# A change to a kernel

A Trainium2 kernel in raw Bass. Each change is traced through the code before it is run; then its result is given, and at the end why.

## The inputs

From the reference program:

~~~python
kernel_name = 'mk_adaln_d2_jaxref_r8_ba14d4'
~~~

The reference program's inputs, by name, type and shape:

~~~text
L0_attn_x: float32 [32, 256, 128]
L0_attn_Wq: float32 [128, 128]
L0_attn_Wk: float32 [128, 128]
L0_attn_Wv: float32 [128, 128]
L0_attn_Wo: float32 [128, 128]
L0_attn_ln_g: float32 [128]
L0_attn_ln_b: float32 [128]
L0_attn_head_scales: float32 [8]
L0_attn_head_dirs: float32 [8, 3]
L0_ffn_gate_w: bfloat16 [32, 128]
L0_ffn_bias: float32 [32]
L0_ffn_W1: bfloat16 [32, 128, 64]
L0_ffn_W3: bfloat16 [32, 128, 64]
L0_ffn_W2: bfloat16 [32, 64, 128]
L0_ffn_sw1: bfloat16 [64, 128]
L0_ffn_sw3: bfloat16 [64, 128]
L0_ffn_sw2: bfloat16 [128, 64]
L0_c: float32 [32, 128]
L0_wmod: float32 [128, 768]
L1_attn_Wk: float32 [128, 128]
L1_attn_bk: float32 [128]
L1_attn_Wq: float32 [128, 128]
L1_attn_bq: float32 [128]
L1_attn_Wv: float32 [128, 128]
L1_attn_bv: float32 [128]
L1_attn_Wbeta: float32 [16, 128]
L1_attn_bbeta: float32 [16]
L1_attn_conv_k: float32 [128, 4]
L1_attn_conv_q: float32 [128, 4]
L1_attn_conv_v: float32 [128, 4]
L1_attn_rms_w: float32 [8]
L1_attn_Wout: float32 [128, 128]
L1_attn_bout: float32 [128]
L1_ffn_norm_scale: float32 [128]
L1_ffn_w_router: float32 [8, 128]
L1_ffn_w_up: float32 [8, 704, 128]
L1_ffn_w_down: float32 [8, 128, 352]
L1_c: float32 [32, 128]
L1_wmod: float32 [128, 768]
~~~

## The kernel

This version passes the check below. Parts that the changes do not touch are left out, as marked.

~~~python
from contextlib import ExitStack
import numpy as np
import concourse.bass as bass
from concourse import mybir
F32 = mybir.dt.float32
BF16 = mybir.dt.bfloat16
U32 = mybir.dt.uint32
ALU = mybir.AluOpType
ACT = mybir.ActivationFunctionType
AX = mybir.AxisListType
B, T, D = 32, 256, 128
N = B * T
LN_EPS = 1e-5
RMS_EPS = 1e-6
CH = 512
# ... lines 16 to 26 left out
E1, HID, K1 = 8, 352, 2
# ... lines 28 to 30 left out
def constants():
# ... lines 32 to 68 left out
    b["ident_bf"] = np.eye(128)
# ... lines 70 to 85 left out
class Scope(ExitStack):
# ... lines 87 to 89 left out
    def sb(self, name, shape, dt=F32):
        return self.enter_context(self.nc.sbuf_tensor(f"{self.name}_{name}", shape, dt))
    def ps(self, name, shape=(128, 512), dt=F32):
        return self.enter_context(self.nc.psum_tensor(f"{self.name}_{name}", list(shape), dt))
# ... lines 94 to 104 left out
def setup_phase(nc, dram, g):
    with Scope(nc, "setup") as s:
# ... lines 107 to 111 left out
        tab_f = s.sb("tab_f", g.tab_bf.shape)
        ps = s.ps("mod", (128, 2, 6, B))
        k = s.sems("tables_in tab_bf weights_in silu_done mod_done mod_read raw_gates abs_done sign_done sign_scaled")
# ... lines 115 to 137 left out
        def _(dve):
            dve.wait_ge(k.tables_in, 32)
            nc.vector.tensor_copy(g.tab_bf[:, :], tab_f[:, :]).then_inc(k.tab_bf, 1)
# ... lines 141 to 183 left out
    SIDE = PAR * TILES
    LAST = NCH // PAR - 1
# ... lines 186 to 207 left out
        both = range(PAR)
# ... lines 209 to 387 left out
def attention_phase(nc, dram, g):
    with Scope(nc, "attn") as s:
# ... lines 390 to 436 left out
        def _(pe):
# ... lines 438 to 465 left out
            def scores(b, par, gr):
                pe.wait_ge(by_group[gr].q_diag, b + 1)
                pe.wait_ge(k.k_ready, b + 1)
                for bank in range(BANKS):
                    pe.wait_ge(by_bank[bank].att_exp, GROUPS * b + gr)
                    here = [n for n, (at, _, _) in KEYS_AT.items() if at == bank]
                    for n in here[1::2]:
                        _, c, size = KEYS_AT[n]
                        pair = score[bank][:, c - size:c + size].rearrange("p (n j) -> p n j", n=2)
                        nc.tensor.matmul(pair[:, :, size - 2 * SLOT:size], g.t("ident_bf"),
                                         g.t("mask_pair").rearrange("p (n j) -> p n j", n=2),
                                         start=n == here[1], stop=False, skip_group_check=True)
                    for n in here:
                        _, c, size = KEYS_AT[n]
                        seen = SLOT * (n + 1) if n in TRIMMED else size
                        last = nc.tensor.matmul(score[bank][:, c:c + seen], q_diag[:, gr, n], kk[:, par, 0:seen],
                                                start=False, stop=n == here[-1], skip_group_check=True)
                    last.then_inc(by_bank[bank].scored, 1)
# ... lines 484 to 516 left out
        def _(act):
# ... lines 518 to 529 left out
            def att_exps(b, gr):
                act.wait_ge(by_group[gr].att_turned, b)
                for bank in range(BANKS):
                    act.wait_ge(by_bank[bank].max_read, GROUPS * b + gr + 1)
                    for n, (at, c, size) in KEYS_AT.items():
                        if at == bank:
                            last = nc.scalar.activation(p_att[:, gr, ROW_OFF[n]:ROW_OFF[n + 1]],
                                                        score[at][:, c:c + SLOT * (n + 1)], ACT.Exp, bias=mx[:, gr, n:n + 1])
                    last.then_inc(by_bank[bank].att_exp, 1)
# ... lines 539 to 561 left out
        def _(dve):
# ... lines 563 to 602 left out
            def read_max(b, gr):
                for bank in range(BANKS):
                    dve.wait_ge(by_bank[bank].scored, GROUPS * b + gr + 1)
                    for at, c, size, n in ((0, 0, 256, 6), (1, 0, 192, 4), (1, 384, 64, 0), (2, 0, 128, 2)):
                        if at == bank:
                            last = nc.vector.tensor_reduce(mx[:, gr, n:n + 2], score[at][:, c:c + 2 * size]
                                                           .rearrange("p (n j) -> p n j", n=2), AX.X, ALU.max, negate=True)
                    last.then_inc(by_bank[bank].max_read, 1)
            def by_key(kind, gr):
                return turned[:, kind, gr, 0:KB * T].rearrange("p (j q) -> p j q", q=T)
            def turn_att(b, gr):
                for bank in range(BANKS):
                    dve.wait_ge(by_bank[bank].att_exp, GROUPS * b + gr + 1)
# ... lines 616 to 680 left out
        def _(pool):
# ... lines 682 to 695 left out
            def add_turned(b, par):
# ... lines 697 to 702 left out
                if b > 1:
                    for bank in range(BANKS):
                        pool.wait_ge(by_bank[bank].scored, GROUPS * (b - 1))
# ... lines 706 to 712 left out
            def spread_queries(b, par):
                pool.wait_ge(k.q_ready, b + 1)
                for gr in range(GROUPS):
                    if b > 0:
                        for bank in range(BANKS):
                            pool.wait_ge(by_bank[bank].scored, GROUPS * (b - 1) + gr + 1)
# ... lines 719 to 755 left out
    def __call__(self, ins, wait=True):
# ... lines 757 to 765 left out
def route_phase(nc, dram, g):
    SIDE = PAR * TILES
    CHOICES = SIDE * K0
    LAST = NCH // PAR - 1
# ... lines 770 to 772 left out
    with Scope(nc, "route") as s:
# ... lines 774 to 777 left out
        before = s.sb("before", [128, 128], BF16)
# ... lines 779 to 808 left out
        mid = s.ps("mid", (128, PAR * CH))
        var = s.ps("var", (128, PAR * CH))
        logits, counts, slots_ps = s.ps("logits"), s.ps("counts"), s.ps("slots_ps")
        c = s.sems("w_in zeroed consts cleared zero_out centered squared var var_turned v guess newton inv unit modulated"
                   " logits turned score rows_read route mask placed counted owned slot spread off by_slot slots_added"
# ... lines 814 to 843 left out
        def _(pe):
            pe.wait_ge(c.consts, 5)
            nc.tensor.matmul(slots_ps[:, 0:3 * E0], zero_bf[:, :], zero_bf[:, 0:3 * E0], start=True, stop=False)
            def center(i):
                pe.wait_ge(c.unit, i)
                for par in range(PAR):
                    last = nc.tensor.matmul(mid[:, half(par)], g.t("center"), g.xT[:, chunk(i, par)], start=True, stop=True)
# ... lines 851 to 857 left out
            def score_and_turn(i):
                pe.wait_ge(c.modulated, i + 1)
                pe.wait_ge(c.score, i)
                for j in range(SIDE):
                    last = nc.tensor.matmul(logits[:, j * E0:(j + 1) * E0], g.xnT[:, tile(i, j)], gate_wf[:, :], start=True, stop=True)
                last.then_inc(c.logits, 1)
# ... lines 864 to 866 left out
            def count(i):
# ... lines 868 to 872 left out
                nc.tensor.matmul(counts[:, 0:WIDTH], before[:, :], flat, start=True, stop=False)
                for d in range(1, SIDE + 1):
                    last = nc.tensor.matmul(counts[:, d * E0:WIDTH], ones[:, :], flat[:, 0:WIDTH - d * E0],
# ... lines 876 to 890 left out
            for i in range(0, LAST + 1):
                count(i)
# ... lines 893 to 904 left out
        def _(act):
            def squares(i):
                act.wait_ge(c.centered, i + 1)
                act.wait_ge(c.var, i)
                nc.scalar.activation(sq[:, :], mid[:, :], ACT.Square).then_inc(c.squared, 1)
# ... lines 910 to 916 left out
            def scores(i):
                act.wait_ge(c.logits, i + 1)
                if i > 1:
                    act.wait_ge(c.route, STEPS * (i - 1))
                nc.scalar.activation(score[:, i % 2].rearrange("p j e -> p (j e)"), logits[:, 0:SIDE * E0], ACT.Sigmoid)\
# ... lines 922 to 972 left out
        def _(dve):
# ... lines 974 to 977 left out
            nc.vector.tensor_copy(before[:, :], g.t("before")).then_inc(c.consts, 1)
# ... lines 979 to 983 left out
            def norm(i):
# ... lines 985 to 1003 left out
                nc.vector.tensor_tensor(unit[:, :], mid[:, :], inv[:, :], ALU.mult).then_inc(c.unit, 1)
            def choose(i):
# ... lines 1006 to 1026 left out
                with nc.allow_low_precision(reason="sums of one-hot rows are 0 or 1"):
# ... lines 1028 to 1038 left out
            def rank(i):
                dve.wait_ge(c.mask, i + 1)
                nc.vector.tensor_tensor(place[:, :, :], counts[:, 0:SIDE * E0].rearrange("p (j e) -> p j e", e=E0),
                                        base[:, None, :].to_broadcast([128, SIDE, E0]), ALU.add).then_inc(c.placed, 1)
                dve.wait_ge(c.placed, i + 1)
                nc.vector.tensor_tensor(base[:, :], base[:, :], counts[:, SIDE * E0:WIDTH], ALU.add).then_inc(c.counted, 1)
# ... lines 1045 to 1077 left out
    LAST = E0 // PAR - 1
# ... lines 1079 to 1236 left out
def project_phase(nc, dram, g):
# ... lines 1238 to 1241 left out
    SIDE = PAR * TILES
    with Scope(nc, "proj") as s:
# ... lines 1244 to 1268 left out
        sums = s.ps("sums", (128, 512))
# ... lines 1270 to 1276 left out
        LAST = NCH // PAR - 1
        cols = lambda i, par: bass.ds(i * (PAR * CH) + par * CH, CH)
        both = range(PAR)
# ... lines 1280 to 1321 left out
        def _(pe):
# ... lines 1323 to 1369 left out
            def sum_squares(i, n):
                if n == 0 and i > 0:
                    pe.wait_ge(c.own, i)
                for par in both:
                    pe.wait_ge((k[par].sq0, k[par].sq1)[n], i + 1)
                    for r in range(TILES):
                        first = n * SUMS + par * TILES + r
                        last = nc.tensor.matmul(sums[:, first:first + SUMS - PAR * TILES + 1:PAR * TILES], sq[:, par, 128 * r:128 * r + 128],
# ... lines 1378 to 1517 left out
        def _(dve):
# ... lines 1519 to 1555 left out
            def roots(run, norm, lengths):
# ... lines 1557 to 1564 left out
                if lengths is not None:
# ... lines 1566 to 1570 left out
                    nc.vector.tensor_scalar(root_v[:, SIDE:], sums[:, 0:2 * SUMS], 1e-30, None, ALU.max).then_inc(c.own, 1)
# ... lines 1572 to 1679 left out
def delta_phase(nc, dram, g):
# ... lines 1681 to 1685 left out
    QUAD = 4
# ... lines 1687 to 1692 left out
    with Scope(nc, "delta") as s:
        W = s.sb("W", [128, RING, DH1, B])
        sW = s.sb("sW", [128, RING, COLS])
        A = s.sb("A", [128, 8, COLS])
# ... lines 1697 to 1708 left out
        def by_batch(x, first, count):
            return x[:, :].rearrange("p (b t) -> p b t", t=T)[:, :, bass.ds(first, count)]
        def by_token(x, first, count):
            return by_batch(x, first, count).rearrange("p b t -> p t b")
# ... lines 1713 to 1923 left out
        def _(pool):
# ... lines 1925 to 1931 left out
            def body(i):
                for t in range(BODY):
                    step = BODY * i + t
                    pool.wait_ge(k.scaled, step + 1)
                    if late(i, step):
                        pool.wait_ge(k.A, step)
                    if late(i, (step - t % 4) // 4 if isinstance(i, int) else 1) and t % 4 == 0:
                        pool.wait_ge(k.m3, 4 * i + t // 4)
                    nc.gpsimd.tensor_tensor(A[:, t % 8], A[:, (t - 1) % 8], sW[:, t % RING], ALU.add).then_inc(k.A, 1)
                    if t % QUAD == QUAD - 1:
                        quad = 4 * i + t // QUAD
                        pool.wait_ge(k.A, step + 1)
                        if late(i, quad - 1):
                            pool.wait_ge(k.out_made, quad - 1)
                        if quad % 2 == 0:
                            pool.wait_ge(k.q_rows, quad // 2 + 1)
                        first = t // QUAD % 2 * QUAD
                        sums = A[:, first:first + QUAD].rearrange("p t (d b) -> p t d b", d=DH1)
                        query = q_rows[:, quad // 2 % 2, first:first + QUAD][:, :, None, :].to_broadcast([128, QUAD, DH1, B])
                        nc.gpsimd.tensor_tensor(m3[:, t // QUAD % 2], sums, query, ALU.mult).then_inc(k.m3, 1)
            bodies(pool, body)
def mix_phase(nc, dram, g):
    I32 = mybir.dt.int32
    HEADS = H1
    SIDE = PAR * TILES
    ROOT = Rstd.STEPS
    RMS, NORM, HEAD = slice(0, SIDE), slice(SIDE, 2 * SIDE), slice(2 * SIDE, 2 * SIDE + SIDE * HEADS)
    ROUTE = 17
    MASKED = 14
    FAR = -3.0e38
    LAST = NCH // PAR - 1
    PIECES = 4
    FLIGHT = 3
    with Scope(nc, "mix") as s:
        w_out = s.sb("w_out", [128, D])
        router = s.sb("router", [128, E1])
        per_channel = s.sb("per_channel", [128, 3])
        sq = s.sb("sq", [128, 2, PAR, CH])
        stats = s.sb("stats", [128, SIDE, 6])
        moments = s.sb("moments", [128, SIDE, 2])
        root_v = s.sb("root_v", [128, HEAD.stop])
        root_y = s.sb("root_y", [128, 2, HEAD.stop])
        root_t = s.sb("root_t", [128, HEAD.stop])
        shift = s.sb("shift", [128, 2, SIDE])
        inv_t = s.sb("inv_t", [128, 128])
        pick = s.sb("pick", [128, SIDE, 128])
        on = s.sb("on", [128, PAR, CH])
        mixed = s.sb("mixed", [128, PAR, CH])
        unit = s.sb("unit", [128, PAR, TILES, D])
        h4 = s.sb("h4", [128, PAR, CH])
        rows = s.sb("rows", [128, 2, PAR, TILES, K1, ROW1])
        ids = s.sb("ids", [128, N // 128, K1], U32)
        slot = s.sb("slot", [128, N // 128 * K1], U32)
        fill = s.sb("fill", [128, 2 * E1, ROW1])
        fill_id = s.sb("fill_id", [128, 2 * E1])
        filled_to = s.sb("filled_to", [128, E1], I32)
        ints = s.sb("ints", [128, E1], I32)
        used = s.sb("used", [128, E1])
        ends = s.sb("ends", [128, E1])
        jump = s.sb("jump", [128, E1])
        past = s.sb("past", [128, TILES1, E1])
        of_tile = s.sb("of_tile", [128, TILES1])
        first_row = s.sb("first_row", [128, TILES1])
        before = s.sb("before", [128, 128], BF16)
        ones = s.sb("ones", [128, 128], BF16)
        score = s.sb("score", [128, SIDE, E1])
        from_end = s.sb("from_end", [128, E1])
        best = s.sb("best", [128, SIDE, K1])
        tied = s.sb("tied", [128, SIDE, E1])
        first = s.sb("first", [128, SIDE])
        rest = s.sb("rest", [128, SIDE, E1])
        onehot = s.sb("onehot", [128, SIDE, K1, E1])
        mask = s.sb("mask", [128, SIDE + 1, E1], BF16)
        less = s.sb("less", [128, SIDE, E1 + K1])
        ex = s.sb("ex", [128, SIDE, E1 + K1])
        total = s.sb("total", [128, SIDE])
        place = s.sb("place", [128, SIDE, E1])
        own = s.sb("own", [128, SIDE, K1, E1])
        place_of = s.sb("place_of", [128, SIDE, K1])
        base = s.sb("base", [128, E1])
        mid = [s.ps(f"mid{par}") for par in range(PAR)]
        front = [s.ps(f"front{par}") for par in range(PAR)]
        rowt = [s.ps(f"rowt{par}") for par in range(PAR)]
# ... lines 2015 to 2021 stand in the diff
        k = [s.sems("sq0 wide on out_made mixed x_added by_token unit by_channel modulated sq2 turned rows_read skipped",
                    par) for par in range(PAR)]
        sent = list(s.sems("sent0 sent1 sent2").values())
        block = s.block()
        cols = lambda i, par: bass.ds(i * (PAR * CH) + par * CH, CH)
        both = range(PAR)
        def sent_by(count, n):
            return (count - n + FLIGHT - 1) // FLIGHT
        @block.sync
        def _(sp):
            for dst, name in ((w_out[:, :], "w1_out"), (router[:, :], "router"), (per_channel[:, :], "cols1")):
                sp.dma_start(dst, dram[name]).then_inc(c.w_in, 16)
            sp.dma_start(g.keptT[:, 0:PAR * CH], g.x_kept[:, 0:PAR * CH]).then_inc(c.x_first, 16)
            sp.dma_start(g.keptT[:, PAR * CH:N], g.x_kept[:, PAR * CH:N]).then_inc(c.x_rest, 16)
            sp.dma_start(g.w_up[:, :, :], dram["w_up"]).then_inc(c.up_in, 16)
            sp.dma_start(g.w_down[:, :, :], dram["w_down"].rearrange("h e p d -> h (e p) d")).then_inc(c.down_in, 16)
            sp.wait_ge(c.filled, 2)
            sp.dma_start(g.rows1[E1 * CAP1:E1 * CAP1 + E1 * 128, :].rearrange("(e p) w -> p e w", p=128), fill[:, E1:2 * E1, :])\
                .then_inc(c.spare_in, 16)
            sp.wait_ge(c.region, 1)
            for e in range(E1):
                end = nc.sync.value_load(filled_to[0:1, e:e + 1], min_val=0, max_val=E1 * CAP1)
                sp.dma_start(g.rows1[bass.ds(end, 128), :], fill[:, e, :]).then_inc(c.fills_in, 16)
            sp.wait_ge(c.down_in, 16)
            sp.wait_ge(c.spare_in, 16)
            sp.wait_ge(c.fills_in, 16 * E1)
        @block.tensor
        def _(pe):
            def sum_heads(i):
                if i > 0:
                    pe.wait_ge(c.heads_read, i)
                if i > 3:
                    pe.wait_ge(c.sums_read, i - 3)
                for par in both:
                    pe.wait_ge(k[par].sq0, i + 1)
                    for r in range(TILES):
                        first = par * TILES + r
                        last = nc.tensor.matmul(head_sums[:, first:first + 128 - SIDE + 1:SIDE], sq[:, 0, par, 128 * r:128 * r + 128],
                                                g.t("same_head")[:, 0:128:DH1], start=True, stop=True)
                last.then_inc(c.heads, 1)
            def narrow(i):
                pe.wait_ge(c.newton, ROOT * (i + 1))
                if i > 0:
                    pe.wait_ge(c.narrow_out, i)
                    pe.wait_ge(k[0].mixed, i)
                nc.tensor.transpose(narrow_ps, root_y[:, i % 2, HEAD], g.t("ident")).then_inc(c.narrow, 1)
            def widen(i):
                pe.wait_ge(c.narrow_out, i + 1)
                for par in both:
                    if i > 0:
                        pe.wait_ge(k[par].mixed, i)
                    for r in range(TILES):
                        last = nc.tensor.matmul(mid[par][:, 128 * r:128 * r + 128], pick[:, par * TILES + r, :], inv_t[:, :],
                                                start=True, stop=True)
                    last.then_inc(k[par].wide, 1)
            def project_out(i, par):
                pe.wait_ge(k[par].on, i + 1)
                nc.tensor.matmul(mid[par][:, :], w_out[:, :], on[:, par, :], start=True, stop=True).then_inc(k[par].out_made, 1)
            def back(i):
                for par in both:
                    pe.wait_ge(k[par].x_added, i + 1)
                    if i > 0:
                        pe.wait_ge(k[par].modulated, i)
                    x = g.keptT[:, cols(i, par)]
                    for r in range(TILES):
                        last = nc.tensor.transpose(front[par][:, 128 * r:128 * r + 128], x[:, 128 * r:128 * r + 128], g.t("ident"))
                    last.then_inc(k[par].by_token, 1)
            def channels(i, par):
                pe.wait_ge(k[par].unit, i + 1)
                for r in range(TILES):
                    last = nc.tensor.transpose(front[par][:, 128 * r:128 * r + 128], unit[:, par, r, :], g.t("ident"))
                last.then_inc(k[par].by_channel, 1)
            def router_and_rows(i):
                if i > 0:
                    pe.wait_ge(c.counted, i)
                for par in both:
                    pe.wait_ge(k[par].modulated, i + 1)
                    if i > 0:
                        pe.wait_ge(k[par].rows_read, i)
                    for r in range(TILES):
                        j = par * TILES + r
                        h = h4[:, par, 128 * r:128 * r + 128]
                        nc.tensor.transpose(rowt[par][:, 128 * r:128 * r + 128], h, g.t("ident"))
                        last = nc.tensor.matmul(logits[:, j * E1:(j + 1) * E1], h, router[:, :], start=True, stop=True)
                    last.then_inc(k[par].turned, 1)
            def sum_rows(i):
                if i > 0:
                    pe.wait_ge(c.sums_read, i)
                for par in both:
                    pe.wait_ge(k[par].sq2, i + 1)
                    for r in range(TILES):
                        j = par * TILES + r
                        last = nc.tensor.matmul(row_sums[:, j:j + 1], sq[:, 1, par, 128 * r:128 * r + 128],
                                                g.t("ones")[:, 0:1], start=True, stop=True)
                last.then_inc(c.row_sums, 1)
            def count(i):
                pe.wait_ge(c.route, ROUTE * i + MASKED)
                if i > 0:
                    pe.wait_ge(c.placed, i)
                    pe.wait_ge(c.counted, i)
                flat = mask[:, :, :].rearrange("p j e -> p (j e)")
                WIDTH = (SIDE + 1) * E1
                nc.tensor.matmul(counts, before[:, :], flat, start=True, stop=False)
                for d in range(1, SIDE + 1):
# ... lines 2126 to 2139 stand in the diff
                if b == 1:
                    count(b - 1)
                for par in both:
                    if b + 1 <= LAST:
                        project_out(b + 1, par)
                    if 0 <= b <= LAST:
                        channels(b, par)
# ... lines 2147 to 2154 stand in the diff
                    router_and_rows(b)
        @block.scalar
        def _(act):
            def head_squares(i):
                if i > 0:
                    act.wait_ge(c.heads, i)
                for par in both:
                    nc.scalar.activation(sq[:, 0, par, :], g.vT[:, cols(i, par)], ACT.Square).then_inc(k[par].sq0, 1)
            def narrow(i):
                act.wait_ge(c.narrow, i + 1)
                if i > 0:
                    for par in both:
                        act.wait_ge(k[par].wide, i)
                nc.scalar.activation(inv_t[:, :], narrow_ps, ACT.Copy).then_inc(c.narrow_out, 1)
            def norm(i):
                act.wait_ge(c.shift, i + 1)
                for par in both:
                    act.wait_ge(k[par].by_token, i + 1)
                    if i > 0:
                        act.wait_ge(k[par].by_channel, i)
                    for r in range(TILES):
                        j = par * TILES + r
                        last = nc.scalar.activation(unit[:, par, r, :], front[par][:, 128 * r:128 * r + 128], ACT.Identity,
                                                    scale=root_y[:, i % 2, SIDE + j:SIDE + j + 1],
                                                    bias=shift[:, i % 2, j:j + 1])
                    last.then_inc(k[par].unit, 1)
            def add_bias(i, par):
                act.wait_ge(k[par].out_made, i + 1)
                if i > 0:
                    act.wait_ge(k[par].x_added, i)
                nc.scalar.activation(mixed[:, par, :], mid[par][:, :], ACT.Identity, bias=per_channel[:, 1:2])\
                    .then_inc(k[par].mixed, 1)
            def modulate(i, par):
                act.wait_ge(k[par].by_channel, i + 1)
                if i > 0:
                    act.wait_ge(k[par].turned, i)
                    act.wait_ge(k[par].skipped, i)
                for j in range(BPC):
                    b = i * (PAR * BPC) + par * BPC + j
                    last = nc.scalar.activation(h4[:, par, j * T:(j + 1) * T], front[par][:, j * T:(j + 1) * T],
                                                ACT.Identity, scale=g.mod[:, 1, 4, bass.ds(b, 1)],
                                                bias=g.mod[:, 1, 3, bass.ds(b, 1)])
                last.then_inc(k[par].modulated, 1)
            def square(i):
                if i > 0:
                    act.wait_ge(c.row_sums, i)
                for par in both:
                    act.wait_ge(k[par].modulated, i + 1)
                    nc.scalar.activation(sq[:, 1, par, :], h4[:, par, :], ACT.Square).then_inc(k[par].sq2, 1)
            def copy_rows(i, par):
                if par == 0:
                    act.wait_ge(c.newton, ROOT * (i + 4))
                act.wait_ge(k[par].turned, i + 1)
                if i > 1:
                    for n, done in enumerate(sent):
                        act.wait_ge(done, 16 * sent_by((i - 1) * SIDE * K1, n))
                for r in range(TILES):
                    j = par * TILES + r
                    last = nc.scalar.activation(rows[:, i % 2, par, r, :, 0:D],
                                                rowt[par][:, None, 128 * r:128 * r + 128].to_broadcast([128, K1, D]),
                                                ACT.Copy, scale=root_y[:, (i + 1) % 2, j:j + 1])
                last.then_inc(k[par].rows_read, 1)
            def exps(i):
                act.wait_ge(c.route, ROUTE * i + MASKED)
                nc.scalar.activation(ex[:, :, :], less[:, :, :], ACT.Exp).then_inc(c.exp, 1)
            def scale_up(n):
                if n == 0:
                    act.wait_ge(c.up_in, 16)
                some = g.w_up[:, n * (2 * E1 // PIECES):(n + 1) * (2 * E1 // PIECES), :]
                nc.scalar.activation(some, some, ACT.Copy, scale=per_channel[:, 2:3]).then_inc(c.up_scaled, 1)
            head_squares(0)
            head_squares(1)
            head_squares(2)
            act.wait_ge(c.w_in, 48)
            for b in range(-1, LAST + 2):
                if b + 1 <= LAST:
                    narrow(b + 1)
                if 0 <= b <= LAST:
                    norm(b)
                if b >= 1:
# ... lines 2235 to 2253 left out
        def _(dve):
            nc.vector.tensor_copy(before[:, :], g.t("before")).then_inc(c.consts, 1)
# ... lines 2256 to 2260 left out
            def roots(run, heads, norm, rms):
# ... lines 2262 to 2274 left out
                if heads is not None:
                    dve.wait_ge(c.heads, heads + 1)
                    nc.vector.tensor_scalar(root_v[:, HEAD], head_sums, 1.0 / DH1, RMS_EPS, ALU.mult, ALU.add)\
                        .then_inc(c.heads_read, 1)
                    dve.wait_ge(c.heads_read, heads + 1)
# ... lines 2280 to 2295 left out
            def scale_heads(i):
                for par in both:
# ... lines 2298 to 2300 left out
                    nc.vector.tensor_tensor(on[:, par, :], mid[par][:, :], g.vT[:, cols(i, par)], ALU.mult).then_inc(k[par].on, 1)
            def add_mixed(i):
                dve.wait_ge(c.x_first if i == 0 else c.x_rest, 16)
                for par in both:
                    dve.wait_ge(k[par].mixed, i + 1)
                    for j in range(BPC):
                        b = i * (PAR * BPC) + par * BPC + j
                        x = g.keptT[:, bass.ds(b * T, T)]
                        last = nc.vector.scalar_tensor_tensor(x, mixed[:, par, j * T:(j + 1) * T],
# ... lines 2310 to 2331 left out
            def choose(i):
# ... lines 2333 to 2335 left out
                nc.vector.tensor_tensor(score[:, :, :], logits.rearrange("p (j e) -> p j e", e=E1),
# ... lines 2337 to 2359 left out
                with nc.allow_low_precision(reason="sums of one-hot rows are 0 or 1"):
                    then(nc.vector.tensor_tensor(mask[:, 0:SIDE, :], onehot[:, :, 0, :], onehot[:, :, 1, :], ALU.add), wait=False)
                return then
            def rank(i):
# ... lines 2364 to 2366 left out
                nc.vector.tensor_tensor(place[:, :, :], counts[:, 0:SIDE * E1].rearrange("p (j e) -> p j e", e=E1),
                                        base[:, None, :].to_broadcast([128, SIDE, E1]), ALU.add).then_inc(c.placed, 1)
                dve.wait_ge(c.placed, i + 1)
                nc.vector.tensor_tensor(base[:, :], base[:, :], counts[:, SIDE * E1:(SIDE + 1) * E1], ALU.add).then_inc(c.counted, 1)
# ... lines 2371 to 2609 left out
def combine_phase(nc, dram, g, out):
    DEEP = 4
    with Scope(nc, "comb") as s:
        rows = s.sb("rows", [128, DEEP, K1, TILES, D])
        mixed = s.sb("mixed", [128, 2, TILES, D])
# ... lines 2615 to 2618 left out
        k = s.sems("mixed turned y back copied")
# ... lines 2620 to 2626 left out
        def _(sp):
            for c in range(NCH):
                if c >= DEEP:
                    sp.wait_ge(k.mixed, c - DEEP + 1)
# ... lines 2631 to 2633 left out
        def _(pe):
            def turn(c):
                pe.wait_ge(k.mixed, c + 1)
                if c > 1:
                    pe.wait_ge(k.y, c - 1)
                for r in range(TILES):
                    last = nc.tensor.transpose(by_channel[c % 2][:, 128 * r:128 * r + 128], mixed[:, c % 2, r, :], g.t("ident"))
# ... lines 2641 to 2666 left out
        def _(dve):
            def add(c):
# ... lines 2669 to 2671 left out
                nc.vector.tensor_tensor(mixed[:, c % 2], rows[:, c % DEEP, 0], rows[:, c % DEEP, 1], ALU.add).then_inc(k.mixed, 1)
# ... lines 2673 to 2732 left out
def build(nc, dram, out):
# ... lines 2734 to 2736 left out
    with ExitStack() as ctx:
        g = Shared()
        g.tab = ctx.enter_context(nc.sbuf_tensor("tables_sb", [128, nf], F32))
        g.tab_bf = ctx.enter_context(nc.sbuf_tensor("tables_bf_sb", [128, nb], BF16))
        def t(name):
            if name in cols:
                return g.tab[:, cols[name][0]:cols[name][1]]
            return g.tab_bf[:, cols_bf[name][0]:cols_bf[name][1]]
# ... lines 2745 to 2784 left out
~~~

## The check

Each version is built for the chip and then run in the instruction-level simulator with its race detector on. The run must end, and the outputs must be finite and agree with the reference within bounds. A version can fail by a data race, a semaphore race, a deadlock, NaN or inf, wrong values, a read of memory that it has not written, or a refusal by the build. The simulator fills memory that was never written with NaN and refuses most reads of bytes that still belong to an earlier tile. The race detector takes semaphore waits and drains, with what follows from them, as order. Queue order serves between TensorE's matmuls and transposes, except in the row-tile case below; on another engine it does not order a compute instruction's write after an earlier compute instruction's read, whatever the distance. It also counts as data races, when nothing orders them, two engines on one PSUM bank and 32-partition quadrant, reads included; two matmuls from different row tiles of one tiling mode into one bank and quadrant; and two Pool instructions in which different Q7 cores both read or both write the same 16 partitions, the cores being counted from each operand's start partition. A wait on an engine's compute instruction covers its earlier compute instructions. Most reads of SBUF or PSUM bytes last written under another tensor's name are refused, padding included.

## Change 1, to the kernel above

~~~diff
--- before.py
+++ after.py
@@ -2015,7 +2015,7 @@
         small = s.ps("small")
         sums = s.ps("sums")
         head_sums, narrow_ps, row_sums = sums[:, 0:128], mid[0][:, 0:128], sums[:, 256:256 + SIDE]
-        logits, counts = small[:, 0:SIDE * E1], small[:, SIDE * E1:(2 * SIDE + 1) * E1]
+        logits, counts, spare = small[:, 0:SIDE * E1], small[:, SIDE * E1:(2 * SIDE + 1) * E1], small[:, 256:512]
         c = s.sems("w_in w_ready x_first x_rest up_in up_scaled down_in consts picks region filled spare_in fills_in table ids_made"
                    " heads heads_read row_sums sums_read norm_v guess newton shift stats moments narrow narrow_out"
                    " logits scored route mask placed counted owned ranked exp named slots")
@@ -2126,14 +2126,20 @@
                     last = nc.tensor.matmul(counts[:, d * E1:WIDTH], ones[:, :], flat[:, 0:WIDTH - d * E1],
                                             start=False, stop=d == SIDE)
                 last.then_inc(c.mask, 1)
+            def keep_warm(count):
+                for _ in range(count):
+                    nc.tensor.matmul(spare, g.t("ident_bf"), g.tab_bf[:, 0:256], start=True, stop=True)
             sum_heads(0)
             sum_heads(1)
             for b in range(-1, LAST + 2):
                 if b + 1 <= LAST:
                     if b == -1:
                         pe.wait_ge(c.picks, SIDE)
+                    keep_warm(8)
                     narrow(b + 1)
+                    keep_warm(6)
                     widen(b + 1)
+                    keep_warm(10)
                 if b == -1:
                     pe.wait_ge(c.w_ready, 2)
                     pe.wait_ge(c.consts, 5)
@@ -2147,8 +2153,10 @@
                 if b + 3 <= LAST:
                     sum_heads(b + 3)
                 if b > 1:
+                    keep_warm(8)
                     count(b - 1)
                 if b + 1 <= LAST:
+                    keep_warm(4)
                     back(b + 1)
                 if 0 <= b <= LAST:
                     sum_rows(b)
~~~

### Trace

**Step 1. The hunks in order.**
- Hunk 1 names `spare = small[:, 256:512]`, a view of the PSUM tensor that already holds `logits` and `counts`.
- Hunk 2 adds `keep_warm(count)`: bf16 matmuls of `ident_bf` against `g.tab_bf[:, 0:256]` into `spare`, with `start=True, stop=True`, no wait and no increment. It is called 8, 6 and 10 times around `narrow(b + 1)` and `widen(b + 1)`.
- Hunk 3 adds 8 calls under `if b > 1:` before `count(b - 1)`, and 4 before `back(b + 1)`.

**Step 2. Are the operands legal and written?** Lhs is 128 by 128 bf16, rhs is 128 rows by 256 columns bf16, output is 256 fp32 columns, 1024 bytes at byte offset 1024. That ends at 2048, the end of the bank. `g.tab_bf` is filled by `nc.vector.tensor_copy(g.tab_bf[:, :], tab_f[:, :])` in the setup phase. Its width `nb` is on an unprinted line, so the 256-column slice is not checked further. Nothing reads `spare`, so its values do not matter.

**Step 3. Which bank does it share?** `s.ps` gives each tensor [128, 512] fp32, one 2 KiB bank. The phase holds two `mid`, two `front`, two `rowt`, `small` and `sums`: eight banks, all of PSUM. `spare` therefore lies in the bank of `logits` and `counts`, over all four quadrants. The Trainium skill's PSUM page says a TensorE write and a VectorE read in one bank and quadrant collide even at disjoint columns.

**Step 4. Does `start=True` harm a sum?** It clears the written-bits of the whole bank. `logits` matmuls each have `start=True, stop=True`, so none accumulates. The `counts` group opens with `start=True` and runs to `stop=d == SIDE` inside one call of `count`; no `keep_warm` falls inside. On the PE, matmuls complete in program order, so no partial sum is overwritten. This concern ends there.

**Step 5. Who reads the bank on another engine?** DVE does, twice: `choose` has `nc.vector.tensor_tensor(score[:, :, :], logits.rearrange(...)`, and `rank` reads `counts[:, 0:SIDE * E1]` and `counts[:, SIDE * E1:(SIDE + 1) * E1]`. In the old code, the next PE write to this bank is held: `router_and_rows` waits on `c.counted`, and `count` waits on `c.route` at `ROUTE * i + MASKED`. Does `keep_warm` get any such wait?

**Step 6. First trips.** At b = -1 nothing has been put in the bank and no DVE read is due. At b = 0 the calls come before `router_and_rows(0)`, the first producer. At b = 1 the body opens with `keep_warm(8)` directly after `router_and_rows(0)` of the previous trip, with no wait in between. `choose(0)` may read `logits` once those matmuls are done. The exact place of `choose` among DVE calls is left out, so an indirect order here cannot be excluded from print alone.

**Step 7. A middle trip, b = 3.** `keep_warm(8)` stands before `count(2)`, whose wait `c.route >= 17 * 2 + 14 = 48` comes after it. Then `keep_warm(4)` follows `count(2)` at once, while `rank(2)` may be reading `counts`. The guard `c.counted` is met only later, in `router_and_rows(3)`.

**Step 8. The last trip, b = LAST + 1.** `b + 1 <= LAST` is false, `0 <= b <= LAST` is false, `b + 3 <= LAST` is false. The PE goes from `router_and_rows(LAST)`, the end of the previous trip, to `if b > 1: keep_warm(8)`, then to `count(LAST)`. No PE wait lies between the final `logits` matmul and these eight writes, so they cannot be ordered after the read in `choose(LAST)`.

Could the read be ordered after them instead? That needs a PE increment after `keep_warm(8)` and before the read. The next is `c.mask` in `count(LAST)`, issued only after `pe.wait_ge(c.route, ROUTE * i + MASKED)`, hence after the mask that `choose(LAST)` makes from those scores. So neither order exists, whatever the unprinted DVE lines hold.

**Step 9. Deadlock and semaphores.** `keep_warm` neither waits nor increments, so no count shifts and no cycle is added.

**Step 10. Weighing.** Values would stay right in order, and waits are untouched. The fault is PE writes to `small` columns 256 to 511 unordered with DVE reads of `logits` in the same bank and quadrants, certain on the last trip and likely met already at b = 1. `rank` reads of `counts` against `keep_warm(4)` are a second exposure. The forecast is a PSUM bank data race.

Verdict before the run: it fails with a data race (chance of passing: 3 in 100).

### Result

The version failed with a data race.

~~~text
PsumBankConflict: PSUM bank conflict (core 0): DVE READ(mix_small) and the earlier PE WRITE(mix_small) both use PSUM bank 6, partitions 0-31, and nothing orders them: the earlier instruction is PE instruction #4333 and engine DVE is only synchronized with PE instructions through #4300.
Prior Instruction I-22348 :  PE Matmult out=[dt.float32@mix_small_set+256:[[512, 128], [1, 256]]] in=[dt.bfloat16@tables_bf_sb_set:[[256, 128], [1, 256]], dt.bfloat16@tables_bf_sb_set:[[256, 128], [1, 128]]] start_tensor_calc=True stop_tensor_calc=True tile_size=(128, 128) tile_position=(0, 0) 
Current Instruction I-23798 : DVE TensorTensor wait:S[mix_turned1]>=1 out=[dt.float32@mix_score_set:[[64, 128], [1, 64]]] in=[dt.float32@mix_small_set:[[512, 128], [1, 64]], dt.float32@mix_root_y_set+144:[[288, 128], [1, 8], [0, 8]]] op=AluOpType.mult  update:S[mix_scored]++1
~~~

## Trying a fix

Step 6 found it: I-23798 waits `mix_turned1>=1`, so it is `choose(0)` reading `mix_small`, bank 6, synchronized through PE #4300, not warm-up #4333. No bank is always free; each warm-up needs one whose readers are done: `mid[1]`, `mid[0]` after `mixed`, `small` after `scored`.

~~~diff
--- before.py
+++ after.py
@@ -2016,5 +2016,5 @@
         sums = s.ps("sums")
         head_sums, narrow_ps, row_sums = sums[:, 0:128], mid[0][:, 0:128], sums[:, 256:256 + SIDE]
-        logits, counts, spare = small[:, 0:SIDE * E1], small[:, SIDE * E1:(2 * SIDE + 1) * E1], small[:, 256:512]
+        logits, counts = small[:, 0:SIDE * E1], small[:, SIDE * E1:(2 * SIDE + 1) * E1]
         c = s.sems("w_in w_ready x_first x_rest up_in up_scaled down_in consts picks region filled spare_in fills_in table ids_made"
                    " heads heads_read row_sums sums_read norm_v guess newton shift stats moments narrow narrow_out"
@@ -2071,4 +2071,6 @@
                     if i > 0:
                         pe.wait_ge(k[par].mixed, i)
+                    if par == 1:
+                        keep_warm(10, mid[1])
                     for r in range(TILES):
                         last = nc.tensor.matmul(mid[par][:, 128 * r:128 * r + 128], pick[:, par * TILES + r, :], inv_t[:, :],
@@ -2127,7 +2129,7 @@
                                             start=False, stop=d == SIDE)
                 last.then_inc(c.mask, 1)
-            def keep_warm(count):
+            def keep_warm(count, bank):
                 for _ in range(count):
-                    nc.tensor.matmul(spare, g.t("ident_bf"), g.tab_bf[:, 0:256], start=True, stop=True)
+                    nc.tensor.matmul(bank[:, 256:512], g.t("ident_bf"), g.tab_bf[:, 0:256], start=True, stop=True)
             sum_heads(0)
             sum_heads(1)
@@ -2136,9 +2138,10 @@
                     if b == -1:
                         pe.wait_ge(c.picks, SIDE)
-                    keep_warm(8)
+                    if b >= 0:
+                        pe.wait_ge(k[1].mixed, b + 1)
+                    keep_warm(8, mid[1])
                     narrow(b + 1)
-                    keep_warm(6)
+                    keep_warm(6, mid[1])
                     widen(b + 1)
-                    keep_warm(10)
                 if b == -1:
                     pe.wait_ge(c.w_ready, 2)
@@ -2154,8 +2157,10 @@
                     sum_heads(b + 3)
                 if b > 1:
-                    keep_warm(8)
+                    pe.wait_ge(c.scored, b)
+                    keep_warm(8, small)
                     count(b - 1)
                 if b + 1 <= LAST:
-                    keep_warm(4)
+                    pe.wait_ge(k[0].mixed, b + 2)
+                    keep_warm(4, mid[0])
                     back(b + 1)
                 if 0 <= b <= LAST:
~~~

Between `mixed` and the next `narrow` or `widen` nobody reads the `mid` bank, and ten warm-ups now stand inside `widen`, before its writes to `mid[1]`. After `scored`, with `counted` already met in `router_and_rows`, `small` has no pending reader. The added waits ask only for what `count`, `back` and `widen` need anyway, so a deadlock is unlikely. The risk left is an unprinted second reader of `logits` or a second increment of `scored`. Chance of passing: 88 in 100.

The patched version passed the check.

The run confirms that the patched order is free of the race and ends; the patched version was not run on a chip. It cures the fault: each warm-up follows its bank's readers. The wait on `scored` rests on left-out lines of `choose`, a risk that the forecast names. Given up is filling after `widen`: the ten matmuls now hold back the second half's `wide`, eight wait for `scored`, and four wait for `k[0].mixed`. No run tested one hunk alone.

## Why change 1 failed

The deciding rule comes from the check and from the Trainium skill's PSUM page: two engines on one bank and quadrant conflict when nothing orders them, even at disjoint columns. Before the change, the waits on `c.counted` and `c.route` kept PE writes off `small` until DVE had read it.

A chip is exposed too: the page measured `PSUM_COLLISION` and wrong read data for TensorE writes overlapping VectorE reads.

The trace in hindsight. Step 3 decided it, by placing `spare` in the bank of `logits` and `counts`; steps 5 to 8 supplied the missing order. Recounted: eight banks, 17 * 2 + 14 = 48, and output bytes 1024 to 2048 all hold.

Step 6 left the b = 1 case open because of left-out DVE lines; the message settles it, since the read waits on `turned1 >= 1`. Step 8 avoided those lines by using the last trip; that pair was not reached, as the check stopped earlier. Step 2 left the `g.tab_bf` width open; the printed operand has 256 columns per row.

The second exposure in steps 7 and 10, `keep_warm(4)` against `rank`, was not reached either. The patched version lacks it, because those four matmuls go to `mid[0]`. It still warms `small` before `count(b - 1)`, but only after `scored`.

To carry over. When filler matmuls are added into unused columns of a PSUM tensor, list every read and write by another engine in that bank and in the quadrants that the filler writes, and find what orders each one before or after the filler, since disjoint columns do not separate them.
